# A change to a kernel

A Trainium2 kernel in Tile for eight cores. Each change is traced through the code before it is run; then its result is given, and at the end why.

## The inputs

From the reference program:

~~~python
kernel_name = 'mk_macaron_d1_jaxref_r8_2dbc9f'
~~~

The reference program's inputs, by name, type and shape, before any split over the cores:

~~~text
L0_attn_q: bfloat16 [2, 512, 512]
L0_attn_w_qkv: bfloat16 [6144, 512]
L0_attn_w_dense: bfloat16 [512, 4096]
L0_ffn_gate_w: bfloat16 [16, 512]
L0_ffn_w_gate_up: bfloat16 [16, 256, 512]
L0_ffn_w_down: bfloat16 [16, 512, 128]
L0_ffn_shared_w_gate_up: bfloat16 [1024, 512]
L0_ffn_shared_w_down: bfloat16 [512, 512]
~~~

## The kernel

This version passes the check below. Parts that the changes do not touch are left out, as marked.

~~~python
from concourse import mybir
import concourse.bass as bass
from concourse.masks import make_identity, make_causal_mask
BF = mybir.dt.bfloat16
F32 = mybir.dt.float32
AF = mybir.ActivationFunctionType
ALU = mybir.AluOpType
AX = mybir.AxisListType
EIGHT = ("core_a", "core_b", "hbm")
def input_shard_spec():
    return {
        "L0_attn_q": (None, EIGHT, None),
        "L0_attn_w_dense": (None, EIGHT),
        "L0_ffn_w_gate_up": (EIGHT, None, None),
        "L0_ffn_w_down": (EIGHT, None, None),
        "L0_ffn_shared_w_down": (None, EIGHT),
    }
class Op:
    __slots__ = (
        "costs", "fn", "reads", "writes", "uses", "new", "lat", "preds", "succs", "level", "start", "end", "eng", "idx",
        "group", "table", "where", "xfer", "slot_at",
    )
class Scheduler:
    LAT = {"PE": 0.24, "V": 0.13, "S": 0.16, "P": 0.15, "D": 2.0, "Q": 0.0}
    TABLE = 1.28
    PRE, POST = 0.4, 0.36
    def __init__(self, slots):
        self.ops = []
        self.slots = slots
        self.writer = {}
        self.tag_of = {}
        self.users = {}
        self.group = None
    def op(self, costs, fn, r=(), w=(), use=(), new=(), xfer=None, table=None):
        o = Op()
        o.costs, o.fn, o.reads, o.writes, o.new = costs, fn, list(r), list(w), list(new)
        o.uses = list(use) + [key for _, key in o.new]
        o.xfer, o.table, o.group = xfer, table, self.group
        o.lat = None if xfer is None else self.PRE + xfer + self.POST
        o.idx = len(self.ops)
        for tag, key in o.new:
            self.tag_of[key] = tag
        for key in o.uses:
            self.users.setdefault(key, []).append(o)
        o.preds = []
        for key in o.reads:
            o.preds += self.writer[key]
        for key in o.writes:
            self.writer.setdefault(key, []).append(o)
        for key in use:
            first = self.users[key][0]
            if first is not o:
                o.preds.append(first)
        o.preds = list({id(p): p for p in o.preds}.values())
        self.ops.append(o)
        return o
    def latency(self, o, eng, to):
        if o.lat is not None:
            return o.lat
        if eng == "PE" and to == "PE":
            return 0.0
        return self.LAT[eng]
# ... lines 63 to 76 left out
    def run(self, prio):
# ... lines 78 to 87 left out
        while ready:
# ... lines 89 to 128 left out
            for key in o.uses:
                slot_held[key][0] = max(slot_held[key][0], o.end)
                left[key] -= 1
                if left[key] == 0:
# ... lines 133 to 138 left out
        order.sort(key=lambda o: o.start)
        return order, max(o.end for o in order)
def c_pe(*cols):
    return {"PE": sum(max(c, 64) for c in cols) / 1950.0 + 0.003 * len(cols)}
def c_v(n):
    return n / 960.0 + 0.065
def c_v2(n):
    return n / 1920.0 + 0.065
def c_s(n):
    return n / 1200.0 + 0.055
SLOTS = {
    "sc": 3, "mm": 2, "tp": 2, "ex": 1,
    "sg": 3, "t1": 3, "act": 3, "p": 6, "pT": 3,
}
BIAS = {
    ("ffn0", 0): 45.1, ("ffn0", 1): -7.05, ("attn", 0): -9.31, ("attn", 1): -10.61, ("ffn1", 0): -10.46, ("ffn1", 1): -60,
}
class Kernel:
    def __init__(self, tc, ins, outs):
        self.tc, self.nc, self.ins, self.out = tc, tc.nc, ins, outs[0]
        self.S = Scheduler(SLOTS)
        self.T = {}
        self.n = 0
    def const(self, name, shape, dt):
        self.T[name] = self.cp.tile(shape, dt, name=name)
        return self.T[name]
    def take(self, tag, key, slot):
        shape, dt, pool = {
            "sc": ([128, 512], F32, self.ps),
            "mm": ([128, 512], F32, self.ps),
            "tp": ([128, 1024], BF, self.ps),
            "ex": ([128, 512], F32, self.ps),
            "sg": ([128, 512], F32, self.wk),
            "t1": ([128, 512], F32, self.wk),
            "act": ([128, 512], BF, self.wk),
            "p": ([128, 512], BF, self.wk),
            "pT": ([128, 4, 4, 128], BF, self.wk),
        }[tag]
        self.T[key] = pool.tile(shape, dt, name=f"{tag}{slot}", bufs=1)
    def op(self, costs, fn, r=(), w=(), use=(), new=(), xfer=None, table=None):
        def emit(o):
            for tag, key in new:
                if key not in self.T:
                    self.take(tag, key, o.where[key])
            fn(o.eng)
        return self.S.op(costs, emit, r, w, use, new, xfer, table)
    def copy(self, eng, out, in_):
        if eng == "V":
            self.nc.vector.tensor_copy(out, in_)
        elif eng == "P":
            self.nc.gpsimd.tensor_copy(out, in_)
        else:
            self.nc.scalar.copy(out, in_)
    def buffers(self):
        shapes = {}
# ... lines 194 to 204 left out
        for q in range(4):
            shapes["part", q] = [128, 512]
        self.X = {}
        for key, shape in shapes.items():
            self.X[key] = self.cp.tile(shape, BF, name="x_" + "_".join(map(str, key)))[:]
        self.weights = {key: self.X[key] for key in self.X if key[0] in ("c0", "c1")}
        for key, ap in self.weights.items():
            self.X[key] = ap[0:32]
        rows = self.cp.tile([128, 8, 512], BF, name="x_rows")
# ... lines 214 to 221 left out
        for r in range(3):
            for b in range(2):
                if r == 2:
                    self.sources[r, b] = self.sources[0, b]
                else:
                    self.sources[r, b] = self.cp.tile([128, 4, 512], BF, name=f"src{r}{b}")
        return list(self.X.values())
    def transfer(self, key):
        return {"c0": 0.18, "c1": 0.09, "part": 0.364, "rows": 0.364}.get(key[0], 1.456)
    def send(self, key, src, r, dst=None, **pattern):
        def fn(eng):
            buf = self.X[key]
            sem = self.cc.sems[self.slot[key]]
            inc = self.cc.remote_dma_broadcast_einops(dst(buf) if dst else buf, src(), remote_sem=sem, **pattern)
            self.cc.wait_inc(sem, inc, acquire=[buf])
        self.op({"P": 0.1}, fn, r=r, w=[("X", key)], xfer=self.transfer(key))
    def send_sum(self, r, b):
        src, dst = self.sources[r, b], self.X["rs", r, b]
        def ready(eng):
            signal = self.cc.sems[self.signal[r, b]]
            inst = self.cc.remote_sem_update_broadcast(signal, release_for_reading=[src[:]])
            self.cc.wait_inc(signal, inst.ins.remote_sem_inc(), block_collective=True, acquire=[])
            sem = self.cc.sems[self.slot["rs", r, b]]
            inc = self.cc.remote_dma_broadcast_einops(
                dst, src[:].rearrange("p t h -> p (t h)"), remote_sem=sem, reduce="R (S p) (q f) -> S (p q) f",
                sizes=dict(p=16, q=8), op=ALU.add,
            )
            self.cc.wait_inc(sem, inc, acquire=[dst], acquire_for_writing=[src[:]])
        self.op({"P": 0.6}, ready, r=[("src", r, b)], w=[("X", ("rs", r, b))], xfer=2.913)
    def load(self, key, fn, nbytes, r=()):
        self.op({"D": nbytes / 330e3 + 0.02}, lambda eng: fn(), r=r, w=[key])
    def loads(self):
        nc, ins = self.nc, self.ins
        T = self.T
# ... lines 256 to 259 left out
        wd = ins["L0_ffn_w_down"]
        dma = nc.sync.dma_start
        self.const("x", [128, 512], BF)
        self.const("g_n", [16, 512], BF)
        self.const("gu_n", [128, 4, 512], BF)
        self.const("sgu_n", [128, 512], BF)
        self.const("dn_n", [128, 2, 4, 128], BF)
        self.const("sd_n", [128, 4, 64], BF)
        self.const("xr", [128, 2, 256], BF)
        self.const("qkv_n", [128, 6, 512], BF)
        self.const("wd_n", [128, 4, 512], BF)
        self.load("x", lambda: dma(out=T["x"][:], in_=x.rearrange("b t h -> (b t) h")), 131072)
        for i in range(2):
# ... lines 273 to 284 left out
            lambda: dma(out=T["sd_n"][:], in_=ins["L0_ffn_shared_w_down"].rearrange("(j p) i -> p j i", p=128)),
            65536,
        )
        def shared(m):
            if m == 0:
                self.pid = nc.sync.partition_id()
            dma(out=T["sgu_n"][m * 64 : m * 64 + 64, :], in_=sgu[bass.ds(self.pid * 64 + 512 * m, 64), :])
        for m in range(2):
            self.load("sgu_n", lambda m=m: shared(m), 65536)
        self.load("xr", lambda: dma(out=T["xr"][:], in_=x.rearrange("b t (g f) -> (t g) b f", g=2)), 131072)
    def attention_loads(self):
        nc, ins, T = self.nc, self.ins, self.T
        wq = ins["L0_attn_w_qkv"]
        dma = nc.sync.dma_start
        def hold(eng):
            a = self.X["ag0", 0]
            nc.gpsimd.tensor_copy(T["qkv_n"][:, :, 0:1], a[:, 0, 0:6].unsqueeze(2))
            nc.gpsimd.tensor_copy(T["wd_n"][:, :, 0:1], a[:, 0, 0:4].unsqueeze(2))
        self.op({"P": 0.2}, hold, r=[("X", ("ag0", 0))], w=["hold"])
        for key, lo, n in (("k", 4096, 128), ("v", 5120, 128), ("q", 0, 512)):
            m = {"q": 0, "k": 4, "v": 5}[key]
            def fn(lo=lo, n=n, m=m):
                dma(
                    out=T["qkv_n"][:, m : m + n // 128, :],
                    in_=wq[bass.ds(self.pid * n + lo, n), :].rearrange("(n p) h -> p n h", p=128),
                )
            self.load((key, "w_n"), fn, n * 1024, r=["hold"])
        self.load(
            "wd_n",
            lambda: dma(out=T["wd_n"][:], in_=ins["L0_attn_w_dense"].rearrange("(j p) c -> p j c", p=128)),
            524288,
            r=["hold"],
        )
    def identity(self):
        nc, T = self.nc, self.T
        self.const("ident", [128, 128], BF)
        self.const("mhalf", [128, 1], F32)
        def ident(eng):
            make_identity(nc, T["ident"][:])
            nc.gpsimd.memset(T["mhalf"][:], -0.5)
        self.op({"P": 0.7}, ident, w=["ident", "mhalf"])
    def constants(self):
        nc, T = self.nc, self.T
        for name, shape, dt in (
            ("identh", [128, 128], BF), ("ones", [128, 128], BF), ("mask", [128, 128], BF), ("identf", [128, 128], F32),
            ("swapf", [128, 128], F32), ("evenf", [128, 64], F32), ("sel", [128, 2, 128], BF), ("id2", [32, 16], BF), ("zero", [128, 16], BF), ("blocks", [128, 16], BF),
        ):
            self.const(name, shape, dt)
        for b in range(2):
            self.const(f"act2{b}", [128, 512], BF)
        def fill(key, ap, value, n, r=("ag0_src",)):
            self.op({"P": n / 1150.0 + 0.03}, lambda eng: nc.gpsimd.memset(ap(), value), r=r, w=[key])
        self.op({"V": 0.14}, lambda eng: nc.vector.memset(T["ones"][:], 1.0), w=["ones"])
        fill("sel0", lambda: T["sel"][:], 0.0, 256)
        fill("zero", lambda: T["zero"][:], 0.0, 16)
        for b in range(2):
            fill(("act2", b), lambda b=b: T[f"act2{b}"][64:128, :], 0.0, 512)
        fill("sdT", lambda: T["sdT"][64:128, :], 0.0, 512)
        for key in (("c0", 0), ("c0", 1), ("c1", 0), ("c1", 1)):
            for lo, hi in ((32, 64), (64, 128)):
                w = self.weights["c0",][:, key[1], :] if key[0] == "c0" else self.weights[key]
                fill(("cz", key), lambda w=w, lo=lo, hi=hi: w[lo:hi, :], 0.0, 512)
        self.op(
            {"P": 0.4}, lambda eng: make_causal_mask(nc, T["mask"][:], mask_val=-1e30), r=["ag0_src"], w=["mask"]
        )
        def vec_consts(eng):
            nc.vector.tensor_scalar(T["identh"][:], T["ident"][:], 0.5, None, op0=ALU.mult)
            nc.vector.tensor_copy(T["identf"][:], T["ident"][:])
            pairs = lambda key: T[key][:].rearrange("p (w g) -> p w g", g=2)
            for g in range(2):
                nc.vector.tensor_copy(pairs("swapf")[:, :, g], pairs("ident")[:, :, 1 - g])
            nc.vector.tensor_copy(T["evenf"][:], pairs("ident")[:, :, 0])
            nc.vector.tensor_reduce(
                T["blocks"][:], T["identh"][:].rearrange("k (r p) -> k p r", p=16), axis=AX.X, op=ALU.max
            )
            nc.vector.tensor_add(T["id2"][:], T["ident"][0:32, 0:16], T["ident"][0:32, 16:32])
        self.op({"V": 1.2}, vec_consts, r=["ident", "ag0_src"], w=["vconst"])
        def sel(eng):
            vpid = nc.vector.partition_id()
            for e in range(2):
                nc.vector.tensor_copy(
                    T["sel"][0:32, e, :], T["id2"][:, bass.ds(vpid * 2 + e, 1)].to_broadcast([32, 128])
                )
        self.op({"V": 0.6}, sel, r=["vconst", "sel0"], w=["sel"])
    def keep_warm(self, order):
        nc, T = self.nc, self.T
        pe = [o for o in order if o.eng == "PE"]
        fillers = []
        last = 0.0
        for i, o in enumerate(pe):
            gap = o.start - last
            if gap > 0.25 and last > 3.0:
                for q in pe[i:]:
                    if q.new and q.slot_at <= last:
                        break
                else:
                    q = None
                n = int((gap - 0.1) / 0.07)
                if q is not None:
                    fillers.append((last, q, n))
            last = o.end
        def fill(q, n):
            tag, key = q.new[0]
            if key not in T:
                self.take(tag, key, q.where[key])
            bank = T[key][:].bitcast(F32) if tag == "tp" else T[key][:]
            for _ in range(n):
                nc.tensor.matmul(bank[:, 0:128], lhsT=T["ident"][:], rhs=T["ident"][:], start=True, stop=True)
        todo = [(o.start, 1, lambda o=o: o.fn(o)) for o in order]
        todo += [(t, 0, lambda q=q, n=n: fill(q, n)) for t, q, n in fillers]
        todo.sort(key=lambda x: x[:2])
        for _, _, fn in todo:
            fn()
    def transposes(self, key, r, blocks, out, cols, cost_scale=1.0):
        nc, T = self.nc, self.T
        tp = ("tp", key)
        def pe(eng):
            t = T[tp]
            for i, blk in enumerate(blocks()):
                n, m = blk.shape[0], blk.shape[1]
                nc.tensor.transpose(t[0:m, i * 128 : i * 128 + n], blk, T["ident"][0:n, 0:n])
        self.op(c_pe(*[128] * cols), pe, r=list(r) + ["ident"], w=[tp], new=[("tp", tp)])
        self.op(
            {"V": c_v2(128 * cols), "S": c_s(128 * cols)},
            lambda eng: self.copy(eng, *out(T[tp])),
            r=[tp],
            w=[key],
            use=[tp],
        )
    def ffn_tiles(self):
        for name, shape in (
            ("guT", [128, 4, 512]), ("sguT", [128, 4, 128]), ("dnT", [128, 2, 512]), ("sdT", [128, 512]), ("gT", [128, 4, 16]),
        ):
            self.const(name, shape, BF)
    def ffn_weights(self):
        T = self.T
        def rows(dst, src_key, src, m, key):
            self.transposes(
                key,
                [src_key] + ([] if key == ("guT", 0) else ["first"]),
                lambda: [src()[:, kk * 128 : kk * 128 + 128] for kk in range(4)],
                lambda t: (T[dst][:, :, m * 128 : m * 128 + 128], t[:, 0:512].rearrange("p (k c) -> p k c", k=4)),
                4,
            )
        self.rows = rows
        for m in range(4):
            rows("guT", ("gu_n", m // 2), lambda m=m: T["gu_n"][:, m, :], m, ("guT", m))
        rows("sguT", "sgu_n", lambda: T["sgu_n"][:], 0, "sguT")
        for e in range(2):
# ... lines 434 to 447 left out
    def attention_weights(self):
        T = self.T
        self.const("qkvT", [128, 4, 768], BF)
        self.const("wdT", [128, 4, 512], BF)
        for m in (4, 0, 5, 1, 2, 3):
            src = {4: "k", 5: "v"}.get(m, "q")
            self.rows("qkvT", (src, "w_n"), lambda m=m: T["qkv_n"][:, m, :], m, ("qkvT", m))
        for h in range(4):
            self.transposes(
# ... lines 457 to 462 left out
    def first_norm(self):
        nc, T = self.nc, self.T
# ... lines 465 to 467 left out
        ):
            self.const(name, shape, dt)
        def stats(eng):
            nc.vector.bn_stats(T["st0"][:], T["x"][:])
            nc.vector.bn_aggr(T["mv0"][:], T["st0"][:])
            nc.vector.tensor_scalar(T["ve0"][:], T["mv0"][:, 1:2], 1e-5, None, op0=ALU.add)
# ... lines 474 to 487 left out
        )
        tp = ("tp", "first")
        def turn(eng):
            for kk in range(4):
                nc.tensor.transpose(
                    T[tp][:].bitcast(BF)[:, kk * 128 : kk * 128 + 128], T["xn0"][:, kk * 128 : kk * 128 + 128], T["ident"][:]
                )
        self.op({"PE": 0.43}, turn, r=["n0", "ident"], w=[tp, "first"], new=[("mm", tp)])
        for b in range(2):
            self.op(
                {"VS"[b]: (c_v2 if b == 0 else c_s)(256)},
                lambda eng, b=b: self.copy(
                    eng, T["ag0_src"][:, b, :, :],
                    T[tp][:].bitcast(BF)[:, 0:512].rearrange("p (k b t) -> p b k t", k=4, b=2)[:, b, :, :],
                ),
                r=[tp], w=["ag0_src", ("ag0_src", b)], use=[tp],
            )
        for b in range(2):
            self.send(("ag0", b), lambda b=b: T["ag0_src"][:, b, :, :], [("ag0_src", b)], repeat="R p c t -> S p c (R t)")
    def first_route(self):
        nc, T = self.nc, self.T
# ... lines 509 to 523 left out
        def pe(eng):
            lg = T[ex]
            for kk in range(4):
                nc.tensor.matmul(lg[:, 0:16], lhsT=T["xT"][:, kk, :], rhs=T["gT"][:, kk, :], start=kk == 0, stop=kk == 3)
            for kk in range(4):
                nc.tensor.matmul(lg[:, 16:32], lhsT=T["ones"][:], rhs=T["gT"][:, kk, :], start=kk == 0, stop=kk == 3)
        self.op(c_pe(*[64] * 8), pe, r=["xT", "gT", "ones"], w=["lg0"], new=[("ex", ex)])
        for name, shape in (("gsum", [128, 16]), ("l0", [128, 16])):
            self.const(name, shape, F32)
        def logits(eng):
            nc.vector.tensor_copy(T["gsum"][:], T[ex][:, 16:32])
            self.logits("l0", 128, T[ex][:, 0:16], T["mv0"][:, 0:1], T["rstd0"][:])
# ... lines 536 to 540 left out
    def logits(self, dst, n, raw, mean, rstd):
        nc, T = self.nc, self.T
        out = T[dst][0:n, :]
        nc.vector.scalar_tensor_tensor(
            out=out, in0=T["gsum"][0:n, :], scalar=mean, in1=raw, op0=ALU.mult, op1=ALU.subtract, reverse1=True
        )
        nc.vector.tensor_scalar(out, out, rstd, None, op0=ALU.mult)
    def route(self, name, ex, logits, r, n):
        nc, T = self.nc, self.T
# ... lines 550 to 552 left out
        ):
            self.const(nm + name, shape, dt)
        t = lambda nm: T[nm + name]
        def top(eng):
            nc.vector.max(t("m8")[0:n, :], logits())
            nc.vector.tensor_scalar(
                t("nmid")[0:n, :], t("m8")[0:n, 0:1], t("m8")[0:n, 1:2], -0.5, op0=ALU.add, op1=ALU.mult
            )
            nc.vector.tensor_scalar(t("msk")[0:n, :], logits(), t("m8")[0:n, 1:2], 0.5, op0=ALU.is_ge, op1=ALU.mult)
# ... lines 562 to 565 left out
            r=[("top", name)],
            w=[("th", name)],
            use=[ex],
            table=("exp", "silu"),
        )
        def weights(eng):
            nc.vector.scalar_tensor_tensor(
                out=t("cw")[0:n, :], in0=t("th")[0:n, :], scalar=1.0, in1=t("msk")[0:n, :], op0=ALU.add, op1=ALU.mult
            )
            nc.vector.tensor_copy(t("cc")[0:n, 0:16], t("cw")[0:n, :])
            nc.vector.tensor_sub(t("cc")[0:n, 16:32], t("cw")[0:n, :], t("cc")[0:n, 0:16])
        self.op({"V": 0.55}, weights, r=[("th", name)], w=[("cc", name)])
        region = lambda: T[ex][0:32, 128:192].bitcast(BF)[:, 0:n]
        self.op(
            c_pe(128),
            lambda eng: nc.tensor.transpose(region(), t("cc")[0:n, :], T["ident"][0:n, 0:n]),
            r=[("cc", name)],
            w=[("ccT", name)],
            use=[ex],
        )
        self.op(
            {"V": 0.13},
            lambda eng: nc.vector.tensor_copy(t("cT")[:, 0:n], region()),
            r=[("ccT", name)],
            w=[("cT", name)],
            use=[ex],
        )
    def by_tile(self, s, b, out, *ins):
        if (s, b) != (1, 1):
            return (out, *ins)
        return (
            out.rearrange("i (q s p) -> i s q p", q=4, s=8),
            *[x.rearrange("i (s q p) -> i s q p", s=8, q=4) for x in ins],
        )
    def ffn(self, s, b):
        nc, T, X = self.nc, self.T, self.X
        if s == 0:
            xkey, ckey = ("X", ("ag0", b)), ("X", ("c0",))
            xk = lambda kk: X["ag0", b][:, kk, :]
            cT = lambda: self.weights["c0",][:, b, :]
        else:
            xkey, ckey = ("X", ("ag", 1, b)), ("X", ("c1", b))
            xk = lambda kk: X["ag", 1, b][:, kk, :]
            cT = lambda: self.weights["c1", b]
        ckeys = [ckey, ("cz", ("c0" if s == 0 else "c1", b))]
        for e in (0, 1, 2):
            g, u, sg, t1, a, cb = [(nm, s, b, e) for nm in ("g", "u", "sg", "t1", "act", "cb")]
            def proj(eng, key, wt, lo):
                for kk in range(4):
                    nc.tensor.matmul(T[key][:], lhsT=T[wt][:, kk, lo : lo + 128], rhs=xk(kk), start=kk == 0, stop=kk == 3)
            if e < 2:
                self.op(
                    c_pe(*[512] * 4), lambda eng, g=g, e=e: proj(eng, g, "guT", e * 256), r=[xkey, ("guT", 2 * e)], w=[g],
                    new=[("sc", g)],
                )
                self.op(
                    c_pe(*[512] * 4), lambda eng, u=u, e=e: proj(eng, u, "guT", e * 256 + 128), r=[xkey, ("guT", 2 * e + 1), g],
                    w=[u], new=[("sc", u)],
                )
                self.op(
                    c_pe(512),
                    lambda eng, cb=cb, e=e: nc.tensor.matmul(
                        T[cb][:].bitcast(F32), lhsT=T["sel"][:, e, :], rhs=cT(), start=True, stop=True
                    ),
                    r=ckeys + ["sel", u], w=[cb], new=[("tp", cb)],
                )
                self.op(
                    {"S": c_s(512)}, lambda eng, g=g, sg=sg: nc.scalar.activation(T[sg][:], T[g][:], AF.Silu), r=[g], w=[sg],
                    use=[g], new=[("sg", sg)], table=("silu",),
                )
                self.op(
                    {"V": c_v(512)}, lambda eng, u=u, sg=sg, t1=t1: nc.vector.tensor_mul(T[t1][:], T[u][:], T[sg][:]),
                    r=[u, sg], w=[t1], use=[u, sg], new=[("t1", t1)],
                )
                self.op(
                    {"V": c_v(512)},
                    lambda eng, a=a, t1=t1, cb=cb: nc.vector.tensor_mul(*self.by_tile(s, b, T[a][:], T[cb][:].bitcast(F32), T[t1][:])),
                    r=[t1, cb], w=[a], use=[t1, cb], new=[("act", a)],
                )
            else:
                self.op(
                    c_pe(*[512] * 4), lambda eng, g=g: proj(eng, g, "sguT", 0), r=[xkey, "sguT"], w=[g], new=[("sc", g)]
                )
                self.op(
                    {"S": c_s(512)},
                    lambda eng, g=g, sg=sg: nc.scalar.activation(T[sg][0:64, :], T[g][0:64, :], AF.Silu),
                    r=[g], w=[sg], use=[g], new=[("sg", sg)], table=("silu",),
                )
                self.op(
                    {"V": c_v(512)},
                    lambda eng, g=g, sg=sg: nc.vector.tensor_mul(
                        *self.by_tile(s, b, T[f"act2{b}"][0:64, :], T[g][64:128, :], T[sg][0:64, :])
                    ),
                    r=[sg, ("act2", b)] + ([("ffn_done", 0, b)] if s else []), w=[a], use=[g, sg],
                )
        acts = [("act", s, b, e) for e in range(3)]
        def down(eng, o, t):
            ws = (T["dnT"][:, 0, :], T["dnT"][:, 1, :], T["sdT"][:])
            av = (T[acts[0]], T[acts[1]], T[f"act2{b}"])
            for i in (2, 0, 1):
                cols = slice(t * 128, t * 128 + 128) if (s, b) == (1, 1) else slice(t, None, 4)
                nc.tensor.matmul(T[o][:], lhsT=av[i][:, cols], rhs=ws[i], start=i == 2, stop=i == 1)
        self.project_out(0 if s == 0 else 2, b, down, 3, acts + [("dnT", 0), ("dnT", 1), "sdT"], acts[:2])
        self.S.writer.setdefault(("ffn_done", s, b), []).extend(self.S.writer[("src", 0 if s == 0 else 2, b)])
    def project_out(self, r, b, mm, n, reads, use):
        nc, T = self.nc, self.T
        src = self.sources[r, b]
        for t in range(4):
            o = ("o", r, b, t)
            self.op(c_pe(*[512] * n), lambda eng, o=o, t=t: mm(eng, o, t), r=reads, w=[o], use=use, new=[("mm", o)])
            self.op(
                {"V": c_v(512), "S": c_s(512)},
                lambda eng, o=o, t=t: self.copy(eng, src[:, t, :], T[o][:]),
                r=[o], w=[("src", r, b)], use=[o],
            )
            if (r, b) == (2, 1):
                self.send(
                    ("part", t), lambda t=t: src[:, t, :], [("src", r, b)], rearrange="R (S p) f -> S (R p) f",
                    sizes=dict(p=16),
                )
        if (r, b) != (2, 1):
            self.send_sum(r, b)
    def output(self, b):
        nc, T, X = self.nc, self.T, self.X
        if b == 0:
            y = self.const("y", [128, 256], BF)
            self.op(
                {"V": 0.34},
                lambda eng: nc.vector.scalar_tensor_tensor(
                    out=y[:], in0=X["rs", 2, 0], scalar=0.5, in1=T["xs_1_0"][:], op0=ALU.mult, op1=ALU.add
                ),
                r=[("X", ("rs", 2, 0)), ("acc", 1, 0)], w=["y"],
            )
            self.send(("ag", 2, 0), lambda: y[:], ["y"], repeat="R p f -> S p R f")
            rows = self.out[0].rearrange("(r t) (g f) -> (t g) r f", r=8, g=2)
            self.op({"D": 1.56}, lambda eng: nc.sync.dma_start(out=rows, in_=X["ag", 2, 0]), r=[("X", ("ag", 2, 0))])
            return
        for q in range(4):
            acc = ("yq", q)
            y = self.const(f"y{q}", [16, 512], BF)
            def residual(eng, q=q, acc=acc):
                out = T[acc][0:16, :]
                nc.tensor.matmul(out, lhsT=T["zero"][:], rhs=T["guT"][:, 0, :], start=True, stop=False)
                for g in range(2):
                    pick = T["ident"][:, q * 32 + g : q * 32 + 32 : 2]
                    for part in ("xhi_1_1", "xlo_1_1"):
                        nc.tensor.matmul(out[:, g * 256 : g * 256 + 256], lhsT=pick, rhs=T[part][:], start=False, stop=False)
            self.op(
                c_pe(512, *[256] * 4), residual, r=[("xhi", 1, 1), ("xlo", 1, 1), "zero", ("src", 2, 1)], w=[("yr", q)],
                new=[("sc", acc)],
            )
            self.op(
                c_pe(512),
                lambda eng, q=q, acc=acc: nc.tensor.matmul(
                    T[acc][0:16, :], lhsT=T["blocks"][:], rhs=X["part", q], start=False, stop=True
                ),
                r=[("yr", q), ("X", ("part", q)), "vconst"], w=[acc], use=[acc],
            )
            for eng, lo in (("V", 0), ("S", 256)):
                self.op(
                    {eng: c_v(256)},
                    lambda eng, acc=acc, y=y, lo=lo: self.copy(eng, y[:, lo : lo + 256], T[acc][0:16, lo : lo + 256]),
                    r=[acc], w=[("y", q)], use=[acc],
                )
            self.send(("rows", q), lambda y=y: y[:], [("y", q)], repeat="R p f -> S p R f")
            rows = self.out[1].rearrange("(r q p) f -> q p r f", r=8, q=4)[q]
            self.op(
                {"D": 0.4}, lambda eng, q=q, rows=rows: nc.sync.dma_start(out=rows, in_=X["rows", q]),
                r=[("X", ("rows", q))],
            )
    def after(self, r, b):
        nc, T, X = self.nc, self.T, self.X
        ex = ("ex", r, b)
        n = f"_{r}_{b}"
        acc = lambda: T["xs" + n][:]
        self.const("xs" + n, [128, 256], F32)
        def begin(eng):
            old = T["xr"][:, b, :] if r == 0 else T[f"xs_{r - 1}_{b}"][:]
            nc.vector.scalar_tensor_tensor(
                out=acc(), in0=X["rs", r, b], scalar=0.5 if r == 0 else 1.0, in1=old, op0=ALU.mult, op1=ALU.add
            )
        self.op(
            {"V": 0.34}, begin, r=[("X", ("rs", r, b)), "xr" if r == 0 else ("acc", r - 1, b)], w=[("acc", r, b)],
        )
        for nm, shape, dt in (
            ("st", [128, 6], F32), ("st2", [128, 2, 6], F32), ("mv", [128, 2], F32), ("ve", [128, 1], F32),
            ("xn", [128, 256], BF), ("hi", [128, 4, 64], BF), ("xhi", [128, 256], BF), ("xlo", [128, 256], BF),
        ):
            self.const(nm + n, shape, dt)
        t = lambda nm: T[nm + n]
        self.op({"V": 0.42}, lambda eng: nc.vector.bn_stats(t("st")[:], acc()), r=[("acc", r, b)], w=[("st", r, b)])
        def swap(eng):
            nc.tensor.matmul(T[ex][:, 256:262], lhsT=T["identf"][:], rhs=t("st")[:], start=True, stop=True)
            nc.tensor.matmul(T[ex][:, 262:268], lhsT=T["swapf"][:], rhs=t("st")[:], start=True, stop=True)
        self.op({"PE": 0.06}, swap, r=[("st", r, b), "vconst"], w=[("pr", r, b)], new=[("ex", ex)])
        def var(eng):
            nc.vector.bn_aggr(t("mv")[:], T[ex][:, 256:268])
            nc.vector.tensor_scalar(t("ve")[:], t("mv")[:, 1:2], 1e-5, None, op0=ALU.add)
        self.op({"V": 0.33}, var, r=[("pr", r, b)], w=[("ve", r, b)], use=[ex])
        self.op(
            {"P": 0.5},
            lambda eng: nc.gpsimd.tensor_tensor(out=t("mv")[:, 1:2], in0=t("ve")[:], in1=T["mhalf"][:], op=ALU.pow),
            r=[("ve", r, b), "mhalf"], w=[("rstd", r, b)],
        )
        self.op(
            {"V": 0.36},
            lambda eng: nc.vector.tensor_scalar(
                t("xn")[:], acc(), t("mv")[:, 0:1], t("mv")[:, 1:2], op0=ALU.subtract, op1=ALU.mult
            ),
            r=[("rstd", r, b)], w=[("xn", r, b)],
        )
        region = lambda: T[ex][:, 384:512].bitcast(BF)
        def turn(eng):
            for c in range(2):
                nc.tensor.transpose(
                    region()[:, c * 128 : c * 128 + 128], t("xn")[:, c * 128 : c * 128 + 128], T["ident"][:]
                )
        self.op(c_pe(128, 128), turn, r=[("xn", r, b)], w=[("t", r, b)], use=[ex])
        by_row = lambda ap: ap.rearrange("p (c w g) -> p g c w", c=2, g=2)
        by_col = lambda ap: ap.rearrange("p (g c) w -> p g c w", g=2)
        self.op(
            {"V": 0.27}, lambda eng: nc.vector.tensor_copy(by_col(t("hi")[:]), by_row(region())), r=[("t", r, b)],
# ... lines 788 to 792 left out
        self.op(
            {"S": c_s(256), "V": c_v(256), "P": 0.35}, lambda eng: self.copy(eng, t("xhi")[:], acc()), r=[("acc", r, b)],
            w=[("xhi", r, b)],
        )
        self.op(
            {"V": c_v(256)}, lambda eng: nc.vector.tensor_sub(t("xlo")[:], acc(), t("xhi")[:]), r=[("xhi", r, b)],
            w=[("xlo", r, b), ("res", r, b)],
        )
        if r == 1:
            self.second_route(b, ex, by_row, by_col)
    def second_route(self, b, ex, by_row, by_col):
        nc, T = self.nc, self.T
        n = f"_1_{b}"
        t = lambda nm: T[nm + n]
        tp = ("tp", "res", b)
        for nm, shape, dt in (("xp", [128, 2, 4, 64], BF), ("l", [64, 16], F32)):
            self.const(nm + n, shape, dt)
        def turn(eng):
            for x, nm in enumerate(("xhi", "xlo")):
                for c in range(2):
                    lo = x * 256 + c * 128
                    nc.tensor.transpose(T[tp][:, lo : lo + 128], t(nm)[:, c * 128 : c * 128 + 128], T["ident"][:])
        self.op(c_pe(*[128] * 4), turn, r=[("xhi", 1, b), ("xlo", 1, b)], w=[tp], new=[("tp", tp)])
        for x in range(2):
            self.op(
                {"V": c_v2(256), "S": c_s(256)},
                lambda eng, x=x: self.copy(
                    eng, by_col(t("xp")[:, x, :, :]), by_row(T[tp][:, x * 256 : x * 256 + 256])
                ),
                r=[tp], w=[("xp", b)], use=[tp],
            )
        def pe(eng):
            for i in range(8):
                nc.tensor.matmul(
                    T[ex][0:64, 272:288], lhsT=t("xp")[:, i // 4, i % 4, :], rhs=T["gT"][:, i % 4, :], start=i == 0, stop=i == 7
                )
        self.op({"PE": 0.5}, pe, r=[("xp", b), "gT"], w=[("lg", b)], use=[ex])
        self.op(
            {"PE": 0.05},
            lambda eng: nc.tensor.matmul(
                T[ex][0:64, 288:290], lhsT=T["evenf"][:], rhs=t("mv")[:], start=True, stop=True
            ),
            r=[("rstd", 1, b)], w=[("mv64", b)], use=[ex],
# ... lines 836 to 843 left out
    def attention(self, b):
        nc, T, X = self.nc, self.T, self.X
        xkey = ("X", ("ag", 0, b))
        xa = lambda: X["ag", 0, b]
        for nm, shape in (("qkT", [128, 5, 512]), ("v", [128, 4, 128]), ("attnT", [128, 4, 512])):
            self.const(f"{nm}{b}", shape, BF)
        for nm in ("nmax", "ssum", "rsum"):
            self.const(f"{nm}{b}", [128, 4, 4, 1], F32)
        qkT, v, attnT, nmax, ssum, rsum = [T[f"{nm}{b}"] for nm in ("qkT", "v", "attnT", "nmax", "ssum", "rsum")]
        for m in (4, 0, 1, 5, 2, 3):
            o = ("qkv", b, m)
            if m == 5:
                def pe(eng, o=o):
                    for t in range(4):
                        for kk in range(4):
                            nc.tensor.matmul(
                                T[o][:, t * 128 : t * 128 + 128], lhsT=xa()[:, kk, t * 128 : t * 128 + 128],
                                rhs=T["qkvT"][:, kk, 640:768], start=kk == 0, stop=kk == 3,
                            )
                self.op(c_pe(*[128] * 16), pe, r=[xkey, ("qkvT", m)], w=[o], new=[("mm", o)])
                out = lambda: v[:].rearrange("p t d -> p (t d)")
            else:
                def pe(eng, o=o, m=m):
                    for kk in range(4):
                        nc.tensor.matmul(
                            T[o][:], lhsT=T["qkvT"][:, kk, m * 128 : m * 128 + 128], rhs=xa()[:, kk, :], start=kk == 0,
                            stop=kk == 3,
                        )
                self.op(c_pe(*[512] * 4), pe, r=[xkey, ("qkvT", m)], w=[o], new=[("mm", o)])
                out = lambda m=m: qkT[:, m, :]
            if m < 4:
                def scaled(eng, o=o, out=out):
                    if eng == "S":
                        nc.scalar.mul(out(), T[o][:], 128.0**-0.5)
                    else:
                        nc.vector.tensor_scalar(out(), T[o][:], 128.0**-0.5, None, op0=ALU.mult)
                self.op({"V": c_v(512), "S": c_s(512)}, scaled, r=[o], w=[("qkvo", b, m)], use=[o])
            else:
                self.op(
                    {"V": c_v(512), "S": c_s(512)}, lambda eng, o=o, out=out: self.copy(eng, out(), T[o][:]), r=[o],
                    w=[("qkvo", b, m)], use=[o],
                )
        for st in range(4):
            pT = ("pT", b, st)
            w = (st + 1) * 128
            per = 512 // w if st < 2 else 1
            for h0 in range(0, 4, per):
                heads = list(range(h0, h0 + per))
                sc, p = ("s", b, st, h0), ("p", b, st, h0)
                def scores(eng, sc=sc, heads=heads, st=st, w=w):
                    for i, h in enumerate(heads):
                        nc.tensor.matmul(
                            T[sc][:, i * w : i * w + w], lhsT=qkT[:, h, st * 128 : st * 128 + 128], rhs=qkT[:, 4, 0:w],
                            start=True, stop=False,
                        )
                        nc.tensor.matmul(
                            T[sc][:, i * w + w - 128 : i * w + w], lhsT=T["ident"][:], rhs=T["mask"][:], start=False, stop=True
                        )
                self.op(
                    c_pe(*[w, 128] * per), scores, r=[("qkvo", b, 4), "mask"] + [("qkvo", b, h) for h in heads], w=[sc],
                    new=[("sc", sc)],
                )
                view = lambda key, w=w, per=per: T[key][:, 0 : per * w].rearrange("p (h w) -> p h w", h=per)
                self.op(
                    {"V": c_v(per * w)},
                    lambda eng, sc=sc, view=view, st=st, h0=h0, per=per: nc.vector.tensor_reduce(
                        nmax[:, st, h0 : h0 + per, 0], view(sc), axis=AX.X, op=ALU.max, negate=True
                    ),
                    r=[sc], w=[("max",) + sc], use=[sc],
                )
                def exps(eng, sc=sc, p=p, st=st, h0=h0, w=w, i=0):
                    nc.scalar.activation(
                        T[p][:, i * w : i * w + w], T[sc][:, i * w : i * w + w], AF.Exp, bias=nmax[:, st, h0 + i, :],
                        accum_out=ssum[:, st, h0 + i, :],
                    )
                for i in range(per):
                    self.op(
                        {"S": c_s(w) + 0.1}, lambda eng, i=i, exps=exps: exps(eng, i=i), r=[("max",) + sc], w=[("e",) + sc],
                        use=[sc] + ([p] if i else []), new=[("p", p)] if i == 0 else [], table=("exp",),
                    )
                self.op(
# ... lines 925 to 927 left out
                    ),
                    r=[("e",) + sc], w=[("rs",) + sc],
                )
                def scale(eng, p=p, view=view, st=st, h0=h0, per=per, w=w):
                    e = nc.gpsimd if eng == "P" else nc.vector
                    e.tensor_mul(view(p), view(p), rsum[:, st, h0 : h0 + per, :].to_broadcast([128, per, w]))
                self.op(
                    {"P": per * w * 0.00215 + 0.08, "V": c_v(per * w)}, scale, r=[("rs",) + sc], w=[("pn",) + sc], use=[p]
                )
            for h0, nh in [(0, 4)] if st < 2 else [(0, 2), (2, 2)]:
                tp = ("tp", b, st, h0)
                groups = [(h - h % per, h % per) for h in range(h0, h0 + nh)]
                blk = st + 1
                def turn(eng, tp=tp, groups=groups, st=st, w=w, blk=blk):
                    for i, (g, j) in enumerate(groups):
                        p = T["p", b, st, g]
                        for t in range(blk):
                            c = (i * blk + t) * 128
                            nc.tensor.transpose(
                                T[tp][:, c : c + 128], p[:, j * w + t * 128 : j * w + t * 128 + 128], T["ident"][:]
                            )
# ... lines 949 to 952 left out
                )
                def back(eng, tp=tp, pT=pT, h0=h0, nh=nh, blk=blk):
                    self.copy(
                        eng,
                        T[pT][:, 0:blk, h0 : h0 + nh, :].rearrange("p t h s -> p h t s"),
                        T[tp][:, 0 : nh * blk * 128].rearrange("p (h t s) -> p h t s", h=nh, t=blk),
                    )
# ... lines 960 to 964 left out
            def pv(eng, o=o, pT=pT, blk=blk):
                for t in range(blk):
                    nc.tensor.matmul(
                        T[o][:], lhsT=v[:, t, :], rhs=T[pT][:, t, :, :].rearrange("p h s -> p (h s)"), start=t == 0,
                        stop=t == blk - 1,
                    )
# ... lines 971 to 978 left out
        def dense(eng, o, t):
            for h in range(4):
                nc.tensor.matmul(T[o][:], lhsT=attnT[:, h, t::4], rhs=T["wdT"][:, h, :], start=h == 0, stop=h == 3)
# ... lines 982 to 1021 left out
~~~

## The check

Each version is built for the chip and then run in the instruction-level simulator with its race detector on. The run must end, and the outputs must be finite and agree with the reference within bounds. A version can fail by a data race, a semaphore race, a deadlock, NaN or inf, wrong values, a read of memory that it has not written, or a refusal by the build. The simulator fills memory that was never written with NaN and refuses most reads of bytes that still belong to an earlier tile. Tile gives a tile its slot at its first write; tiles of one tag take their slots in the order in which the code first writes them, while other ready work may be reordered; a deadlock over slots is found when the kernel is built. The race detector takes semaphore waits and drains, with what follows from them, as order. Queue order serves between TensorE's matmuls and transposes, except in the row-tile case below; on another engine it does not order a compute instruction's write after an earlier compute instruction's read, whatever the distance. It also counts as data races, when nothing orders them, two engines on one PSUM bank and 32-partition quadrant, reads included; two matmuls from different row tiles of one tiling mode into one bank and quadrant; and two Pool instructions in which different Q7 cores both read or both write the same 16 partitions, the cores being counted from each operand's start partition. A wait on an engine's compute instruction covers its earlier compute instructions. Most reads of SBUF or PSUM bytes last written under another tensor's name are refused, padding included.

## Change 1, to the kernel above

~~~diff
--- before.py
+++ after.py
@@ -327,7 +327,7 @@
         nc, T = self.nc, self.T
         for name, shape, dt in (
             ("identh", [128, 128], BF), ("ones", [128, 128], BF), ("mask", [128, 128], BF), ("identf", [128, 128], F32),
-            ("swapf", [128, 128], F32), ("evenf", [128, 64], F32), ("sel", [128, 2, 128], BF), ("id2", [32, 16], BF), ("zero", [128, 16], BF), ("blocks", [128, 16], BF),
+            ("swapf", [128, 128], F32), ("evenf", [128, 64], F32), ("sel", [128, 2, 128], BF), ("id2", [32, 16], BF), ("blocks", [128, 16], BF),
         ):
             self.const(name, shape, dt)
         for b in range(2):
@@ -336,7 +336,6 @@
             self.op({"P": n / 1150.0 + 0.03}, lambda eng: nc.gpsimd.memset(ap(), value), r=r, w=[key])
         self.op({"V": 0.14}, lambda eng: nc.vector.memset(T["ones"][:], 1.0), w=["ones"])
         fill("sel0", lambda: T["sel"][:], 0.0, 256)
-        fill("zero", lambda: T["zero"][:], 0.0, 16)
         for b in range(2):
             fill(("act2", b), lambda b=b: T[f"act2{b}"][64:128, :], 0.0, 512)
         fill("sdT", lambda: T["sdT"][64:128, :], 0.0, 512)
@@ -608,7 +607,7 @@
             xk = lambda kk: X["ag", 1, b][:, kk, :]
             cT = lambda: self.weights["c1", b]
         ckeys = [ckey, ("cz", ("c0" if s == 0 else "c1", b))]
-        for e in (0, 1, 2):
+        for e in (2, 0, 1) if s else (0, 1, 2):
             g, u, sg, t1, a, cb = [(nm, s, b, e) for nm in ("g", "u", "sg", "t1", "act", "cb")]
             def proj(eng, key, wt, lo):
                 for kk in range(4):
@@ -627,20 +626,25 @@
                     lambda eng, cb=cb, e=e: nc.tensor.matmul(
                         T[cb][:].bitcast(F32), lhsT=T["sel"][:, e, :], rhs=cT(), start=True, stop=True
                     ),
-                    r=ckeys + ["sel", u], w=[cb], new=[("tp", cb)],
+                    r=ckeys + ["sel", g if b else u], w=[cb], new=[("tp", cb)],
                 )
                 self.op(
                     {"S": c_s(512)}, lambda eng, g=g, sg=sg: nc.scalar.activation(T[sg][:], T[g][:], AF.Silu), r=[g], w=[sg],
                     use=[g], new=[("sg", sg)], table=("silu",),
                 )
-                self.op(
-                    {"V": c_v(512)}, lambda eng, u=u, sg=sg, t1=t1: nc.vector.tensor_mul(T[t1][:], T[u][:], T[sg][:]),
-                    r=[u, sg], w=[t1], use=[u, sg], new=[("t1", t1)],
-                )
+                mid, end = (cb, u) if b else (u, cb)
+                bank = lambda key: T[key][:].bitcast(F32)
                 self.op(
                     {"V": c_v(512)},
-                    lambda eng, a=a, t1=t1, cb=cb: nc.vector.tensor_mul(*self.by_tile(s, b, T[a][:], T[cb][:].bitcast(F32), T[t1][:])),
-                    r=[t1, cb], w=[a], use=[t1, cb], new=[("act", a)],
+                    lambda eng, mid=mid, sg=sg, t1=t1: nc.vector.tensor_mul(T[t1][:], bank(mid), T[sg][:]),
+                    r=[mid, sg], w=[t1], use=[mid, sg], new=[("t1", t1)],
+                )
+                self.op(
+                    {"V": c_v(512)},
+                    lambda eng, a=a, t1=t1, end=end: nc.vector.tensor_mul(
+                        *self.by_tile(s, b, T[a][:], bank(end), T[t1][:])
+                    ),
+                    r=[t1, end], w=[a], use=[t1, end], new=[("act", a)],
                 )
             else:
                 self.op(
@@ -700,33 +704,29 @@
             rows = self.out[0].rearrange("(r t) (g f) -> (t g) r f", r=8, g=2)
             self.op({"D": 1.56}, lambda eng: nc.sync.dma_start(out=rows, in_=X["ag", 2, 0]), r=[("X", ("ag", 2, 0))])
             return
+        old = self.const("old", [16, 4, 512], F32)
+        def by_rows(eng):
+            for q in range(4):
+                for g in range(2):
+                    nc.sync.dma_start(
+                        out=old[:, q, g * 256 : g * 256 + 256], in_=T["xs_1_1"][q * 32 + g : q * 32 + 32 : 2, :]
+                    )
+        self.op({"D": 3.0}, by_rows, r=[("acc", 1, 1)], w=["old"])
         for q in range(4):
             acc = ("yq", q)
             y = self.const(f"y{q}", [16, 512], BF)
-            def residual(eng, q=q, acc=acc):
-                out = T[acc][0:16, :]
-                nc.tensor.matmul(out, lhsT=T["zero"][:], rhs=T["guT"][:, 0, :], start=True, stop=False)
-                for g in range(2):
-                    pick = T["ident"][:, q * 32 + g : q * 32 + 32 : 2]
-                    for part in ("xhi_1_1", "xlo_1_1"):
-                        nc.tensor.matmul(out[:, g * 256 : g * 256 + 256], lhsT=pick, rhs=T[part][:], start=False, stop=False)
-            self.op(
-                c_pe(512, *[256] * 4), residual, r=[("xhi", 1, 1), ("xlo", 1, 1), "zero", ("src", 2, 1)], w=[("yr", q)],
-                new=[("sc", acc)],
-            )
             self.op(
                 c_pe(512),
                 lambda eng, q=q, acc=acc: nc.tensor.matmul(
-                    T[acc][0:16, :], lhsT=T["blocks"][:], rhs=X["part", q], start=False, stop=True
+                    T[acc][0:16, :], lhsT=T["blocks"][:], rhs=X["part", q], start=True, stop=True
                 ),
-                r=[("yr", q), ("X", ("part", q)), "vconst"], w=[acc], use=[acc],
-            )
-            for eng, lo in (("V", 0), ("S", 256)):
-                self.op(
-                    {eng: c_v(256)},
-                    lambda eng, acc=acc, y=y, lo=lo: self.copy(eng, y[:, lo : lo + 256], T[acc][0:16, lo : lo + 256]),
-                    r=[acc], w=[("y", q)], use=[acc],
-                )
+                r=[("X", ("part", q)), "vconst"], w=[acc], new=[("sc", acc)],
+            )
+            self.op(
+                {"V": c_v(512)},
+                lambda eng, q=q, acc=acc, y=y: nc.vector.tensor_add(y[:], T[acc][0:16, :], old[:, q, :]),
+                r=[acc, "old"], w=[("y", q)], use=[acc],
+            )
             self.send(("rows", q), lambda y=y: y[:], [("y", q)], repeat="R p f -> S p R f")
             rows = self.out[1].rearrange("(r q p) f -> q p r f", r=8, q=4)[q]
             self.op(
~~~

### Trace

1. Hunks in order.
 - `constants`: the `zero` tile ([128,16] bf16) and its Pool `fill` go.
 - `ffn` loop: expert order becomes `(2, 0, 1)` when `s` is 1.
 - `ffn` body: the gate broadcast `cb` waits on `g` instead of `u` when `b` is 1; for b=1 the first product reads `cb` and the second reads `u` (tags sc, tp, sg, t1, act).
 - `output(1)`: a new SBUF tile `old` [16,4,512] F32 is filled by eight sync DMAs from `xs_1_1`. The zeroing matmul and the identity picks go. The `blocks` matmul becomes `start=True` and allocates the sc bank. One Vector add replaces two copies.

2. Does a reader of `zero` survive? Among printed lines the only readers were `lhsT=T["zero"][:]` and the dependency `"zero"` in the residual op, both deleted. `sel0` is a different key. The left-out lines cannot be checked for this name. In the printed code nothing dangles.

3. Does the order (2,0,1) break a dependency or a tuple index? `acts = [("act", s, b, e) for e in range(3)]` is still indexed by e. `down` uses `T[acts[0]]`, `T[acts[1]]` and `T[f"act2{b}"]`, so trace order does not matter to it. At s=1, e=2 writes act2 with `r=[sg, ("act2", b)] + [("ffn_done", 0, b)]`. The ffn_done list is filled by the earlier `ffn(0, b)` from the writers of `("src", 0, b)`, which are copies coming after the down matmuls that read act2. The overwrite is therefore placed after those reads in emission order, and Tile adds the WAR wait. The key exists when read, since pass 0 is traced first for the passing version to build too, and the new loop order moves this read only within one call.

4. Are closures bound correctly? `mid, end = (cb, u) if b else (u, cb)` is rebound each trip. The first lambda has `mid=mid, sg=sg, t1=t1`, and the second has `a=a, t1=t1, end=end`. `bank` is rebound per trip to an equivalent lambda taking `key` and reading only `T`. `s` and `b` are arguments of the `ffn` call, constant within it. Trip (s=1,b=1,e=0): t1 = cb·silu(g), a = t1·u. Trip (0,0,1): t1 = u·silu(g), a = t1·cb. The last trip (1,1,1) has the b=1 form. The product is the same up to rounding.

5. Shapes and banks of these products: `T[u][:].bitcast(F32)` is F32 to F32, width 512. The tp tile is 1024 bf16, which is 512 F32. Each multiply has one PSUM input (`bank(mid)` or `bank(end)`) and one SBUF input (sg or t1), both F32. The Trainium skill's PSUM page allows a Vector instruction at most one tensor input from PSUM; that holds. For (1,1), `by_tile` permutes only the output to (q s p) and views both inputs as (s q p) in the order i s q p; 4·8·16 = 512. `u` and `t1` are both in natural token order, so elements pair correctly, as `cb` and `t1` did.

6. Are dependencies and uses carried over? The first op has `r=[mid, sg]`, `use=[mid, sg]`. The second has `r=[t1, end]`, `use=[t1, end]`. For b=1 `cb` is released after the first product and `u` after the second, matching the actual readers. `g` is still used by Silu. The broadcast's `g if b else u` only adds order; its data come from `sel`, `ckeys` and the zero fills, all still in `r`.

7. Can slots now deadlock? With b=1 and e=0: g takes sc, Silu takes sg and frees g, cb takes tp, the first product takes t1 and frees cb and sg, and then `u` needs an sc slot. `u` waits only for `g` and x. A t1 waiting on `u` needs an sc slot held by something that can drain: a `g` drains by Silu, which needs an sg slot. In b=1 the sg drains on cb and t1, in b=0 on u and t1. Three t1 slots and at most two t1 tiles per (s,b) ease this. A cycle would need several calls interleaved adversely; allocation is made in `run`, whose deciding lines are left out. No printed line shows a cycle. Emission follows time order, and each slot's tile is a `bufs=1` name reused only after its last user in that schedule.

8. Does `old` hold the right rows? The deleted pick was `ident[:, q*32+g : q*32+32 : 2]`, so out row p, half g was row q·32+g+2p of xhi+xlo, that is of the F32 `xs_1_1`. The DMA source `xs_1_1[q*32+g : q*32+32 : 2, :]` gives q=0,g=0: 0,2..30; q=1,g=1: 33,35..63; q=3,g=1: 97..127. Each is 16 rows by 256, into `old[:, q, g*256 : g*256+256]`, [16,256]. All eight slices cover 4·2·256 columns, so every byte of `old` is written. The partition step is in dim 0 of a DMA pattern, not in a later dim, so the mis-addressing rule for later dims does not apply. Both sides are F32, so no cast is asked of the sync queue.

9. Is `xs_1_1` final when read? `begin` for r=1 writes it under `("acc",1,1)`, and `by_rows` has that in `r`. No printed code rewrites it; `output(0)` reads only `xs_1_0`. Tile orders the Vector write before the DMA reads, and the DMAs before the add by their semaphores. The writes of these DMAs on one queue are unordered, but the eight destinations are disjoint.

10. Is the single matmul a closed group? `start=True, stop=True` on `T[acc][0:16, :]` is 512 F32 wide, one bank, M=16. Since first_mm clears the written bits over the bank and quadrant and overwrites, stale data or filler matmuls from `keep_warm` cannot be added. `new=[("sc", acc)]` gives the bank its owner; a filler writing that bank early is also TensorE and is followed in queue order. `blocks` comes from `identh` (0.5), so the half scale stays.

11. The add: in0 PSUM F32 rows 0–15, in1 SBUF F32 rows 0–15, out bf16 SBUF [16,512]. It is legal and elementwise, so no accumulation in low precision. The Vector and Scalar halves that read the same bank are now one instruction, so there is one engine fewer on it. `send(("rows", q))` reads `("y", q)`, whose only writer is this add.

12. Was a wait lost with `("src",2,1)`? It held the residual back. The new matmul waits on `("X", ("part", q))`, whose send reads `("src", 2, 1)`, and whose `wait_inc` acquires the buffer. Four accumulators on three sc slots drain by the add, which needs only `old`, and that depends on an earlier acc.

13. Space: `old` adds 8 KiB per partition, less the small `zero`. The total cannot be formed because part of `buffers` is left out. This stays the least certain point, with the scheduler of step 7.

14. Weighing: no fault was found. The riskiest new access is the partition-strided DMA read of `xs_1_1`; `r=[("acc", 1, 1)], w=["old"]` together with `r=[acc, "old"]` closes its order. The forecast is a pass, with residual doubt over SBUF room and slot scheduling.

Verdict before the run: it passes the check (chance of passing: 83 in 100).

### Result

The version passed the check.

## Why change 1 passed

A near version read memory that it had not written, or went out of bounds:

~~~text
concourse.bass_interp.WorkerFailure: Worker process crashed during simulation: 1 (exit code 1), 2 (exit code 1), 3 (exit code 1), 5 (exit code 1), 6 (exit code 1), 7 (exit code 1), 8 (exit code 1)
Worker 1 raised ValueError: xs_1_1_226: access pattern [[512, 16], [1, 512]] at element offset 0, with 4-byte elements, spans bytes [0, 2048) of each partition, counted from the tensor's first byte there, but the tensor's bytes there are [0, 1024). On trn2 a run past the end does not wrap into the next partition: it lands on whatever is allocated after the tensor in the same one. Keep the access inside the tensor, or allocate one tensor that covers the whole range
[cut]
~~~

From that version to this one:

~~~diff
--- before.py
+++ after.py
@@ -708,9 +708,9 @@
         def by_rows(eng):
             for q in range(4):
-                nc.sync.dma_start(
-                    out=old[:, q, :].rearrange("p (g f) -> p g f", g=2),
-                    in_=T["xs_1_1"][q * 32 : q * 32 + 32, :].rearrange("(p g) f -> p g f", g=2),
-                )
-        self.op({"D": 0.5}, by_rows, r=[("acc", 1, 1)], w=["old"])
+                for g in range(2):
+                    nc.sync.dma_start(
+                        out=old[:, q, g * 256 : g * 256 + 256], in_=T["xs_1_1"][q * 32 + g : q * 32 + 32 : 2, :]
+                    )
+        self.op({"D": 3.0}, by_rows, r=[("acc", 1, 1)], w=["old"])
         for q in range(4):
             acc = ("yq", q)
~~~

The place most easily broken is the read of the residual in `by_rows`. Rows q·32+g+2p of `xs_1_1` must land on partition p of `old`, with g choosing the half. In a DMA's SBUF-side pattern the Trainium skill's DMA page takes the partition from dim 0 only. A later dim that steps a whole partition is applied inside the same partition.

The near version viewed 32 rows as `"(p g) f -> p g f"`. Its g step is one row, 256 elements, so it joined with f into the message's `[[512, 16], [1, 512]]`. That is 512 elements of 4 bytes, or [0, 2048), in a tile with only [0, 1024) in each partition. The message rejects it as an access out of bounds, at offset 0, the q=0 read.

`in_=T["xs_1_1"][q * 32 + g : q * 32 + 32 : 2, :]` keeps the step of two partitions in dim 0 and reads 256 elements, 1024 bytes, per partition. Eight such DMAs fill `old` completely, since 4·2·256 = 2048 columns. `r=[("acc", 1, 1)]` and `r=[acc, "old"]` order them in the scheduler, and Tile adds the waits.

The new `start=True, stop=True` matmul overwrites all 512 columns of the 16 rows that the add reads, so it needs no zeroing matmul before it.

On a chip. No chip run of this version is shown, and a pass in the simulator leaves that open.

The trace in hindsight. The forecast was right. Step 8 decided it: it worked out the rows for three pairs of q and g, and closed the risk by the rule that a DMA's partition step must sit in dim 0, which is exactly what the near version broke. One clause of step 7 is too narrow: `u` waits not only for `g` and x but also for its weights, `("guT", 2 * e + 1)`, which does not change the forecast. The result settles the doubts of steps 7 and 13: the slot schedule built without a deadlock, and the 8 KiB of `old` fitted. Both steps rested on left-out lines, of `run` and `buffers`. Step 2 likewise could not see whether an omitted line still named `zero`; the build shows none that mattered.

To carry over. When a matmul pick of alternate rows is replaced by a DMA from SBUF, write out the source pattern in [step, count] form: the partition step must stay in dim 0, and each later run must fit within one partition's bytes of the tile.
